# A change to a kernel

A Trainium2 kernel in raw Bass. Each change is traced through the code before it is run; then its result is given, and at the end why.

## The inputs

From the reference program:

~~~python
kernel_name = 'mk_flamingo_gated_d2_seqx_r8_eb2b2c'
~~~

The reference program's inputs, by name, type and shape:

~~~text
x: float32 [32, 128, 128]
ctx_1024: float32 [32, 77, 128]
mask_SxS2_bk1: bool [128, 77]
g_xattn: float32 [2]
g_ffn: float32 [2]
L0_xattn_w_q: float32 [128, 128]
L0_xattn_w_k: float32 [128, 128]
L0_xattn_w_v: float32 [128, 128]
L0_ffn_Wg: float32 [128, 8]
L0_ffn_W1: float32 [8, 128, 256]
L0_ffn_b1: float32 [8, 256]
L0_ffn_W2: float32 [8, 256, 128]
L0_ffn_b2: float32 [8, 128]
L1_xattn_wq: float32 [128, 128]
L1_xattn_bq: float32 [128]
L1_xattn_wk: float32 [128, 128]
L1_xattn_bk: float32 [128]
L1_xattn_wv: float32 [128, 128]
L1_xattn_bv: float32 [128]
L1_xattn_wo: float32 [128, 128]
L1_xattn_bo: float32 [128]
L1_ffn_W_gate_router: float32 [128, 8]
L1_ffn_expert_bias: float32 [8]
L1_ffn_Wg: float32 [8, 128, 96]
L1_ffn_Wu: float32 [8, 128, 96]
L1_ffn_Wd: float32 [8, 96, 128]
L1_ffn_Wg_s: float32 [128, 96]
L1_ffn_Wu_s: float32 [128, 96]
L1_ffn_Wd_s: float32 [96, 128]
~~~

## The kernel

This version passes the check below. Parts that the changes do not touch are left out, as marked.

~~~python
from contextlib import ExitStack
import concourse.bass as bass
from concourse import mybir
F32 = mybir.dt.float32
F32R = mybir.dt.float32r
BF16 = mybir.dt.bfloat16
F16 = mybir.dt.float16
U8 = mybir.dt.uint8
ALU = mybir.AluOpType
ACT = mybir.ActivationFunctionType
AX = mybir.AxisListType
P = 128
D = 128
NB = 32
TG = 4
NG = NB // TG
GT = TG * P
S2 = 77
SK = 78
GK = TG * SK
E = 8
# ... lines 22 to 35 left out
class Group:
    def __init__(self, i, c):
        self.i, self.c, self.parity = i, c, c % 2
    def at(self, n, k):
        return n * self.c + k if self.i is None else self.i * (2 * n) + (n * self.c + k)
    def pair(self, n, k):
        return n * (self.c // 2) + k if self.i is None else self.i * n + (n * (self.c // 2) + k)
    def tiles(self):
        return bass.ds(self.at(TG, 0), TG)
# ... lines 45 to 48 left out
def pipeline(eng, step, after_first=None):
    step(Group(None, 0), None, None)
    if after_first:
        after_first()
    step(Group(None, 1), Group(None, 0), None)
    with eng.Fori(0, (NG - 2) // 2) as i:
        step(Group(i, 2), Group(i, 1), Group(i, 0))
        step(Group(i, 3), Group(i, 2), Group(i, 1))
    step(None, Group(None, NG - 1), Group(None, NG - 2))
    step(None, None, Group(None, NG - 1))
class Link:
    def __init__(self, eng, sem, g, n):
        self.eng, self.sem, self.g, self.n, self.k = eng, sem, g, n, 0
    def __call__(self, ins, wait=None):
# ... lines 63 to 77 left out
WPIECE = NW // NG
assert WPIECE * NG == NW and WCOL["wg0"][1] <= WPIECE
def flamingo_kernel(nc, x, ctxT, mask, gates, ident_in, rank_in, weights, wq0, wk0, wv0T,
# ... lines 81 to 83 left out
    def sb(name, shape, dt=F32):
        return scope[0].enter_context(nc.sbuf_tensor(name, shape, dt))
    def new_scope():
        if scope[0] is not ctx:
            scope[0].close()
        scope[0] = ExitStack()
    def sem(name):
        return ctx.enter_context(nc.semaphore(name))
    with ctx:
        psum = ctx.enter_context(nc.psum_tensor("psum", [P, 8, 512], F32))
        bank = [psum[:, i, :] for i in range(8)]
        x_all = sb("x_all", [P, NB, D])
        xh = sb("xh", [P, NG, GT], F32R)
        xl = sb("xl", [P, NG, GT], F32R)
# ... lines 98 to 104 left out
        tg = sb("tg", [P, 4])
# ... lines 106 to 122 left out
        bq1 = sb("bq1", [P, 1])
        bk1 = sb("bk1", [P, 1])
        wv1 = sb("wv1", [P, P])
# ... lines 126 to 132 stand in the diff
        mask_f = sb("mask_f", [P, SK])
        mask_bf = sb("mask_bf", [P, SK], BF16)
        some_key = sb("some_key", [P, 1])
# ... lines 136 to 141 left out
        xn = sb("xn", [P, 2, TG, D])
# ... lines 143 to 146 left out
        ROUTE_BUFS = ("val", "pick", "tmp", "first", "second", "sig", "wt")
# ... lines 148 to 151 left out
        s_small = sem("small_weights_loaded")
# ... lines 153 to 155 left out
        s_split = sem("weights_split")
# ... lines 157 to 159 left out
        s_m0 = sem("m0_product")
        s_m0e = sem("m0_copied")
        s_out = [sem("out_stored0"), sem("out_stored1")]
        s_route = sem("routing_done")
# ... lines 164 to 166 left out
        first = [
            (w_wq0[:], wq0), (w_wk0[:], wk0), (w_wv0[:], wv0T), (gate_in[:], gates), (ident[:], ident_in),
        ]
        small = [
            (rank[:], rank_in), (b1s[:], b1),
            (wk1[:], wks), (bq1[:], bqs), (bk1[:], bks), (wv1[:], wvT), (bv1[:], bv), (wo1[:], woT),
            (bo1[:], bo), (eb1[:], ebias), (mask_u8[:], mask),
# ... lines 174 to 177 left out
        def wait_apart(eng, s, value):
            eng.wait_ge(s, value)
            if isinstance(value, int):
                return
            if isinstance(eng, bass.BassVectorEngine):
                eng.memset(spare_v[:], 0.0)
            else:
                eng.tensor_tensor(spare_q[:], half_neg[0:1, 0:1], half_neg[0:1, 0:1], ALU.add)
        class LayerNorm:
            def __init__(self, name, t_bank, bufs, to_split=True, dst=None):
                self.bank, self.bufs, self.split, self.dst = t_bank, bufs, to_split, dst
                self.stats_ready = sem(f"{name}_stats_ready")
                self.rstd_ready = sem(f"{name}_rstd_ready")
                self.xn_ready = sem(f"{name}_xn_ready")
                self.t_ready = sem(f"{name}_transposed")
                self.hi_done = sem(f"{name}_high_done")
                self.lo_done = sem(f"{name}_low_done")
# ... lines 195 to 214 left out
            def dve_norm(self, v, g):
# ... lines 216 to 221 left out
                ins.then_inc(self.xn_ready, 1)
            def pool_norm(self, q, g):
                _, m, _, rs, xo = self.bufs
                p = g.parity
                q.tensor_tensor(xo[:, p], x_all[:, g.tiles(), :],
                                m[:, p, :, 0:1].broadcast_to([P, TG, D]), ALU.subtract).then_inc(self.centred, 1)
                q.wait_ge(self.rstd_ready, g.at(1, 1))
                q.wait_ge(self.centred, g.at(1, 1))
                q.tensor_tensor(xo[:, p], xo[:, p], rs[:, p, :].unsqueeze(2).broadcast_to([P, TG, D]),
                                ALU.mult).then_inc(self.xn_ready, 1)
            def pe_transpose(self, pe, g):
                xo = self.bufs[4]
                pe.wait_ge(self.xn_ready, g.at(1, 1))
# ... lines 235 to 237 left out
            def act_high(self, a, g):
                a.wait_ge(self.t_ready, g.at(1, 1))
                if self.split:
                    o = xh[:, g.cols(1), :]
                    a.activation(o, self.bank.rearrange("p (a c) -> p a c", a=1), ACT.Copy).then_inc(self.hi_done, 1)
                else:
                    a.activation(self.dst[:, g.parity, :], self.bank, ACT.Copy).then_inc(self.hi_done, 1)
            def dve_low(self, v, g):
                v.wait_ge(self.hi_done, g.at(1, 1))
                v.tensor_tensor(xl[:, g.cols(1), :], self.bank.rearrange("p (a c) -> p a c", a=1),
                                xh[:, g.cols(1), :].bitcast(F32), ALU.subtract).then_inc(self.lo_done, 1)
        class RouterLogits:
            def __init__(self, name, ln, wh, wl, lt_bank, lg_bank):
# ... lines 251 to 254 left out
                self.lg_copied = sem(f"{name}_logits_copied")
            def pe_product(self, pe, g):
                pe.wait_ge(self.ln.lo_done, g.at(1, 1))
# ... lines 258 to 262 left out
            def act_copy(self, a, g):
                a.wait_ge(self.lt_ready, g.at(1, 1))
                a.activation(lt_s[:, g.parity, :], self.lt_bank, ACT.Copy).then_inc(self.lt_copied, 1)
# ... lines 266 to 271 left out
            def dve_copy(self, v, g):
                v.wait_ge(self.lg_ready, g.at(1, 1))
                v.tensor_copy(logits[:, g.tiles(), :],
                              self.lg_bank.rearrange("p (t e) -> p t e", t=TG)[:, :, 0:E]).then_inc(self.lg_copied, 1)
# ... lines 276 to 279 left out
        def sp_x(sp, g):
            xv = x.rearrange("b p d -> p b d")
            sp.dma_start(x_all[:, g * TG:(g + 1) * TG, :], xv[:, g * TG:(g + 1) * TG, :]).then_inc(s_x[g % 2], 16)
        def sp_setup(sp):
            for dst, src in first:
# ... lines 285 to 295 left out
        def act_setup(a):
            a.wait_ge(s_first, 16 * len(first))
            a.activation(tg[:], gate_in[:], ACT.Tanh).then_inc(s_tanh, 1)
            a.wait_ge(s_m0, 1)
            a.activation(w_m0[:], bank[0][:, 0:P], ACT.Copy).then_inc(s_m0e, 1)
            a.wait_ge(s_dvec, 1)
        act_parts.append(act_setup)
        def pe_setup(pe):
            pe.wait_ge(s_first, 16 * len(first))
            pe.matmul(bank[0][:, 0:P], w_wk0[:], w_wq0[:], start=True, stop=True).then_inc(s_m0, 1)
            pe.wait_ge(s_m0e, 1)
        pe_parts.append(pe_setup)
        def dve_setup_late(v):
            k = [1]
            def link(ins):
                k[0] += 1
                ins.then_inc(s_dvec, 1)
                v.wait_ge(s_dvec, k[0])
            v.memset(mask_f[:, S2:SK], 0.0)
            link(v.memset(ones_row[:], 1.0))
            v.wait_ge(s_small, 16 * len(small))
            v.tensor_copy(ident_bf[:], ident[:])
            link(v.tensor_copy(mask_f[:, 0:S2], mask_u8[:]))
            v.tensor_scalar(mask_bf[:], mask_f[:], MASK_FILL, None, ALU.mult)
            link(v.tensor_reduce(some_key[:], mask_f[:, 0:S2], AX.X, ALU.min))
            v.tensor_scalar(exp_scale[:], some_key[:], -float(DH) ** -0.5, float(DH) ** -0.5, ALU.mult,
# ... lines 322 to 333 stand in the diff
        def pool_split(q, a):
            q.wait_ge(s_split_hi, a.at(1, 1))
            cols = a.cols(WPIECE)
            q.tensor_tensor(w_lo[:, cols], stage[:, a.parity, :], w_hi[:, cols].bitcast(F32),
                            ALU.subtract).then_inc(s_split, 1)
# ... lines 339 to 341 left out
        vpe0, rstd0, xn0 = sb("vpe0", [P, 2, TG]), sb("rstd0", [P, 2, TG]), sb("xn0", [P, 2, TG, D])
        with_a = dict(
            xt=sb("a_xt", [P, 2, GT]), k0=sb("a_k0", [P, 2, GK]), v0=sb("a_v0", [S2, 2, GT]),
# ... lines 345 to 357 left out
        ln0 = LayerNorm("a_ln0", bank[0], (stats0, mv0, vpe0, rstd0, xn0), to_split=False, dst=A["xt"])
        ln1 = LayerNorm("a_ln1", bank[6], (stats, mv, vpe, rstd, xn))
        lg0 = RouterLogits("a_router", ln1, wg0h, wg0l, bank[7], bank[6])
        def sp_a(sp):
            for g in range(NG):
# ... lines 363 to 365 left out
                if g + 1 < NG:
# ... lines 367 to 369 left out
                if g == 2:
                    for dst, src in small:
                        sp.dma_start(dst, src).then_inc(s_small, 16)
                if g >= 2:
                    sp.wait_ge(s_split, g - 1)
                sp.dma_start(stage[:, g % 2, :], weights[:, g * WPIECE:(g + 1) * WPIECE]).then_inc(s_dma[g % 2], 16)
        sp_parts.append(sp_a)
        def pool_a(q):
            def step(a, m, t):
# ... lines 379 to 383 left out
            pipeline(q, step)
        pool_parts.append(pool_a)
        def pe_a(pe):
            def step(a, m, t):
                if m:
# ... lines 389 to 391 left out
                    if not (m.i is None and m.c == 0):
                        pe.wait_ge(a_sub, m.at(1, 0))
                    for b in range(TG):
                        ins = pe.matmul(bank[3][:, b * SK:(b + 1) * SK], A["xt"][:, p, b * P:(b + 1) * P],
                                        A["k0"][:, p, b * SK:(b + 1) * SK], start=True, stop=True)
                    ins.then_inc(a_s_ready, 1)
                if a:
                    p = a.parity
                    first = a.i is None and a.c == 0
# ... lines 401 to 405 left out
                    pe.matmul(bank[1][:, 0:GK], w_m0[:], ctxg[:, p, :], start=True, stop=True).then_inc(a_k_ready, 1)
# ... lines 407 to 410 left out
                if m:
                    p = m.parity
                    pe.wait_ge(a_exp, m.at(1, 1))
                    if not (m.i is None and m.c == 0):
                        pe.wait_ge(a_pt_done, m.at(1, 0))
                    for b in range(TG):
                        ins = pe.transpose(bank[4][0:S2, b * P:(b + 1) * P], A["pr"][:, p, b, :], ident[:])
# ... lines 418 to 420 left out
                if m:
# ... lines 422 to 424 left out
                    if not (m.i is None and m.c == 0):
                        pe.wait_ge(a_res, m.at(1, 0))
                    for b in range(TG):
                        ins = pe.matmul(bank[5][:, b * P:(b + 1) * P], A["pt"][:, p, b * P:(b + 1) * P],
# ... lines 429 to 432 left out
                if t:
                    if t.i is None and t.c == 0:
                        pe.wait_ge(s_split, 1)
                    lg0.pe_product(pe, t)
                    lg0.pe_transpose(pe, t)
            pipeline(pe, step)
        pe_parts.append(pe_a)
        def act_a(a_):
            def step(a, m, t):
                if a:
                    p = a.parity
                    a_.wait_ge(a_k_ready, a.at(1, 1))
                    a_.activation(A["k0"][:, p, :], bank[1][:, 0:GK], ACT.Copy).then_inc(a_k_done, 1)
                    a_.wait_ge(a_v_ready, a.at(1, 1))
                    a_.activation(A["v0"][:, p, :], bank[2][0:S2, :], ACT.Copy).then_inc(a_v_done, 1)
                if m:
                    p = m.parity
                    a_.wait_ge(a_sub, m.at(1, 1))
                    a_.activation(A["pr"][:, p, :, :], A["sm"][:, p, :, :], ACT.Exp,
                                  bias=zero_col[:, 0:1], scale=float(D) ** -0.5).then_inc(a_exp, 1)
                    a_.wait_ge(a_pt_ready, m.at(1, 1))
                    a_.activation(A["pt"][:, p, :], bank[4][0:S2, :], ACT.Copy).then_inc(a_pt_done, 1)
# ... lines 455 to 460 left out
                if t:
                    lg0.act_copy(a_, t)
                    if not m:
                        Route(0, HEAD, rt_tail).act_ratio(a_)
            pipeline(a_, step)
        act_parts.append(act_a)
        def dve_a(v):
            route = Route(0, HEAD, route_buffers(stage[:].rearrange("p a c -> p (a c)")))
            def step(a, m, t):
                if t:
                    p = t.parity
                    v.wait_ge(a_o_ready, t.at(1, 1))
                    for b in range(TG):
                        ins = v.scalar_tensor_tensor(
                            out=x_all[:, t.tile(b), :], in0=bank[5][:, b * P:(b + 1) * P].rearrange("p (a c) -> p a c", a=1),
                            scalar=A["rg"][:, p, b:b + 1], in1=x_all[:, t.tile(b), :], op0=ALU.mult, op1=ALU.add)
# ... lines 477 to 487 stand in the diff
                    s = bank[3][:, 0:GK].rearrange("p (b k) -> p b k", b=TG)[:, :, 0:S2]
                    link = Link(v, a_ch1, m, 1)
                    link(v.tensor_reduce(A["mx"][:, p, :], s, AX.X, ALU.max))
                    v.tensor_tensor(A["sm"][:, p, :, :], s,
                                    A["mx"][:, p, :].unsqueeze(2).broadcast_to([P, TG, S2]), ALU.subtract).then_inc(a_sub, 1)
                if a:
                    wait_apart(v, s_x[a.parity], a.pair(16, 16))
                    ln0.dve_stats(v, a)
# ... lines 496 to 501 stand in the diff
                        v.wait_ge(ln0.t_ready, a.at(1, -1))
                    ln0.dve_norm(v, a)
                if m:
# ... lines 505 to 507 left out
                    link(v.tensor_reduce(A["rs"][:, p, :], A["pr"][:, p, :, :], AX.X, ALU.add))
                    link(v.reciprocal(A["ri"][:, p, :], A["rs"][:, p, :]))
                    if m.i is None and m.c == 0:
                        v.wait_ge(s_tanh, 1)
                    v.tensor_scalar(A["rg"][:, p, :], A["ri"][:, p, :], tg[:, 0:1], None, ALU.mult).then_inc(a_rg, 1)
                    v.wait_ge(a_rg, m.at(1, 1))
                if t:
                    ln1.dve_low(v, t)
                    if not m:
                        route.weights(v)
                    lg0.dve_copy(v, t)
            pipeline(v, step)
        dve_parts.append(dve_a)
        HEAD, TAIL = slice(0, NB - TG), slice(NB - TG, NB)
# ... lines 522 to 525 left out
        class Route:
            links = exps = asks = rounds = 0
            def __init__(self, layer, tiles, rt):
                self.layer, self.tiles, self.rt = layer, tiles, rt
                self.n = tiles.stop - tiles.start
                self.r1 = {n: r1[n][:, tiles] for n in r1}
# ... lines 532 to 535 left out
            def bc(self, t):
                return t.unsqueeze(2).broadcast_to([P, self.n, E])
            def pick(self, v, values, best, onehot):
                rt, r1, link = self.rt, self.r1, self.link
                rankb = rank[:].unsqueeze(1).broadcast_to([P, self.n, E])
# ... lines 541 to 545 left out
            def act_sigmoid(self, a):
                a.activation(self.rt["wt"][:], logits[:, self.tiles, :], ACT.Exp, bias=zero_col[:, 0:1],
                             scale=-1.0).then_inc(s_re, 1)
            def act_ratio(self, a):
                Route.asks += 1
                a.wait_ge(s_ract, Route.asks)
                a.activation(self.r1["e"], self.r1["d"], ACT.Exp, bias=zero_col[:, 0:1]).then_inc(s_re, 1)
            def first(self, v):
                rt, r1, link = self.rt, self.r1, self.link
                if self.layer == 0:
                    self.values = logits[:, self.tiles, :]
                else:
                    Route.exps += 1
                    v.wait_ge(s_re, Route.exps)
                    link(v, v.tensor_scalar(rt["tmp"][:], rt["wt"][:], 1.0, None, ALU.add))
                    link(v, v.reciprocal(rt["sig"][:], rt["tmp"][:]))
                    link(v, v.tensor_tensor(rt["val"][:], rt["sig"][:],
                                            eb1[:].unsqueeze(1).broadcast_to([P, self.n, E]), ALU.add))
                    self.values = rt["val"][:]
                self.pick(v, self.values, r1["m"], rt["first"][:])
            def second(self, v):
                rt, r1 = self.rt, self.r1
                self.link(v, v.scalar_tensor_tensor(out=rt["wt"][:], in0=rt["first"][:], scalar=TAKEN,
                                                    in1=self.values, op0=ALU.mult, op1=ALU.add))
# ... lines 570 to 572 left out
            def weights(self, v):
# ... lines 574 to 594 left out
                v.tensor_tensor(sc_l[:, self.tiles, :], rt["pick"][:], sc_h[:, self.tiles, :].bitcast(F32),
                                ALU.subtract).then_inc(s_route, 1)
                v.wait_ge(s_route, Route.rounds)
            def all(self, v):
                self.first(v)
                self.second(v)
                self.weights(v)
# ... lines 602 to 605 left out
        class ExpertPass:
            def __init__(self, name, n, y):
# ... lines 608 to 615 left out
                self.scaled = sem(f"{name}_hidden_scaled")
                self.hi_done = sem(f"{name}_hidden_high")
                self.lo_done = sem(f"{name}_hidden_low")
# ... lines 619 to 622 left out
            def first(self, g):
                return g.i is None and g.c == 0
# ... lines 625 to 630 left out
            def dve_place(self, v, a):
# ... lines 632 to 634 left out
                v.tensor_copy(ss[:, p, :, 0:E], sc_h[:, a.tiles(), :].bitcast(F32))
                v.tensor_copy(ss[:, p, :, 32:32 + E], sc_l[:, a.tiles(), :].bitcast(F32)).then_inc(self.ss_ready, 1)
# ... lines 637 to 641 left out
            def act_place(self, a_, a, misc):
                a_.wait_ge(self.st_ready, a.at(1, 1))
                a_.activation(st[:, a.parity, :], misc, ACT.Copy).then_inc(self.st_done, 1)
            def act_high(self, a_, g, k):
                self.before(a_, self.scaled, g, k, 0)
                self.before(a_, self.used, g, k, 2)
                q = (self.n * g.c + k) % 2
                a_.activation(*self.high(q), ACT.Copy).then_inc(self.hi_done, 1)
            def dve_low(self, v, g, k):
# ... lines 651 to 653 left out
                v.tensor_tensor(o, i0, i1, ALU.subtract).then_inc(self.lo_done, 1)
            def act_y(self, a_, t, ybank):
                a_.wait_ge(self.used, t.at(self.n, self.n))
                a_.activation(self.y[:, t.parity, :], ybank, ACT.Copy).then_inc(self.y_done, 1)
# ... lines 658 to 662 left out
            def dve_residual(self, v, t, misc):
                v.wait_ge(self.yt_ready, t.at(1, 1))
                xt = x_all[:, t.tiles(), :]
                v.tensor_tensor(xt, misc.rearrange("p (b c) -> p b c", b=TG), xt, ALU.add).then_inc(self.res, 1)
                wait_apart(v, self.res, t.at(1, 1))
        Z, SBC, Y, MISC = [bank[0:2], bank[2:4]], [bank[4], bank[5]], bank[6], bank[7]
        xb = ExpertPass("b", E, B["y"])
        Bb = B
        xb.high = lambda q: (Bb["hh"][:, q, :, :], Bb["hs"][:, q, :, :])
        xb.low = lambda q: (Bb["hl"][:, q, :, :], Bb["hs"][:, q, :, :], Bb["hh"][:, q, :, :].bitcast(F32))
        ln2 = LayerNorm("b_ln", MISC, (stats, mv, vpe, rstd, xn))
        def w1s(w, e, c):
            return w[:, (e * HC + c) * P:(e * HC + c + 1) * P]
        c_prepare = {}
        def pe_b(pe):
            pe.wait_ge(s_split, NG)
            pe.wait_ge(ln1.lo_done, NG)
            def up(g, e):
# ... lines 681 to 689 left out
                xb.before(pe, xb.scaled, g, e, 2)
                pe.matmul(SBC[q], sel0[:, e, :], st[:, g.parity, :], start=True, stop=True).then_inc(xb.bc_ready, 1)
            def down(g, e):
                q = e % 2
                if e == 0:
                    if not xb.first(g):
# ... lines 696 to 698 left out
                xb.before(pe, xb.lo_done, g, e, 0)
                for c in range(HC):
                    ins = product3(pe, Y, w1s(w2h, e, c), w1s(w2l, e, c), Bb["hh"][:, q, c, :], Bb["hl"][:, q, c, :],
# ... lines 702 to 707 stand in the diff
                    pe.wait_ge(xb.st_done, a.at(1, 1))
                elif not xb.first(t):
                    pe.wait_ge(ln2.lo_done, t.at(1, 0))
                xb.pe_y(pe, t, MISC)
            def step(a, m, t):
                for e in range(E if m else LAG):
# ... lines 714 to 720 left out
                    if t and not m and e < 2:
                        c_prepare["pe"](pe, e)
                    if m and e == 2 and a:
                        place(a)
                    if m and e == 7 and t:
                        ln2.pe_transpose(pe, t)
                if not m:
                    if a:
                        place(a)
                    if t:
                        y_back(a, t)
                        c_prepare["pe"](pe, 2)
                        ln2.pe_transpose(pe, t)
            pipeline(pe, step)
        pe_parts.append(pe_b)
        def act_b(a_):
            tail = Route(0, TAIL, rt_tail)
            def relu(g, e):
                q = e % 2
                xb.before(a_, xb.z_ready, g, e, 0)
                xb.before(a_, xb.scaled, g, e, 2)
# ... lines 742 to 744 left out
            def step(a, m, t):
                if m:
                    for e in range(E):
                        if e == LAG and t:
                            xb.act_y(a_, t, Y)
                        relu(m, e)
# ... lines 751 to 762 stand in the diff
                        c_prepare["act"](a_, 0)
# ... lines 764 to 777 stand in the diff
                xb.before(v, xb.bc_ready, g, e, 0)
                xb.before(v, xb.lo_done, g, e, 2)
                v.tensor_tensor(Bb["hs"][:, q, :, :], Bb["hr"][:, q, :, :],
                                SBC[q].unsqueeze(1).broadcast_to([P, HC, GT]), ALU.mult).then_inc(xb.scaled, 1)
# ... lines 782 to 784 left out
            def step(a, m, t):
                if m:
                    for e in range(E):
                        scale(m, e)
                        g, k = xb.prev(m, t, e)
                        if g:
# ... lines 791 to 796 stand in the diff
                        if e == 5 and t:
                            ln2.dve_norm(v, t)
                        if e == 7 and t:
                            ln2.dve_low(v, t)
                else:
                    if a:
                        xb.dve_place(v, a)
                    if t:
                        low(t, E - 1)
                        c_prepare["dve"](v, 0)
                        xb.dve_residual(v, t, MISC)
                        ln2.dve_stats(v, t)
# ... lines 809 to 822 stand in the diff
        NQ = TG * NC4
        NHALF = NQ // 2
        VC = DH + 1
# ... lines 826 to 836 left out
        on = sb("c_on", [P, TG, D])
        ot = sb("c_ot", [P, GT])
# ... lines 839 to 842 left out
        kb0 = sb("c_kb0", [P, NC4, HQ, TG, SK], F32R)
# ... lines 844 to 850 left out
        qk_in = [sem("c_heads_placed0"), sem("c_heads_placed1")]
        kb_zero, pv_zero = sem("c_keys_cleared"), sem("c_pv_cleared")
        s1_ready, s1_max, s1_sub, s1_exp = sem("c_scores"), sem("c_max"), sem("c_shifted"), sem("c_exp")
# ... lines 854 to 860 stand in the diff
        ln3 = LayerNorm("c_ln", M1, (stats, mv, vpe, rstd, xn))
        lg1 = RouterLogits("c_router", ln3, wg1h, wg1l, M1, M1)
        def before(eng, s, n, g, k, back=0, wait=None):
            if g.i is None and n * g.c + k - back < 0:
# ... lines 865 to 873 left out
        def sp_c(sp):
            def load_context(a):
                if a.i is None and a.c < 2:
                    sp.wait_ge(a_v_ready, NG)
# ... lines 878 to 883 left out
            def place_keys(a):
                p = a.parity
                if a.i is None and a.c < 2:
# ... lines 887 to 897 left out
            def place_queries(a):
                p = a.parity
                sp.wait_ge(q_spread[p], a.pair(16, 16))
                if a.i is None and a.c == 0:
                    sp.wait_ge(xb.used, NG * E)
# ... lines 903 to 905 left out
            def step(a, m, t):
# ... lines 907 to 912 left out
            pipeline(sp, step)
        sp_parts.append(sp_c)
        def pe_c(pe, early_only=False):
            def prepare(a, u):
# ... lines 917 to 921 left out
                else:
                    if o is bank[5]:
# ... lines 924 to 927 left out
            def prepare_values(a):
                before(pe, u_read, NU, a, 0 if a.i is None and a.c == 0 else 1)
                for b in range(TG):
                    ins = pe.matmul(prep_bank(a, 2)[0:S2, b * D:(b + 1) * D], ctxg[:, a.parity, b * SK:b * SK + S2], wv1[:],
                                    start=True, stop=True)
                ins.then_inc(v_ready, 1)
            def scores(m, h):
                b = h // 2
                before(pe, s1_sub, NHALF, m, h, 1)
                if h == 0:
                    pe.wait_ge(qk_in[m.parity], m.pair(240, 240))
                    if m.i is None and m.c == 0:
                        pe.wait_ge(v_copied, 1)
                for k in range(2):
                    c = (h % 2) * 2 + k
                    o = bank[k][:, 0:GK]
                    pe.matmul(o, ident_bf[:], mask_bf[:].unsqueeze(1).broadcast_to([P, HQ, SK]), start=True, stop=False)
# ... lines 945 to 947 left out
            def transpose(g, q):
# ... lines 949 to 951 left out
                for j in range(HQ):
                    ins = pe.transpose(bank[2 + q % 2][0:S2, j * P:(j + 1) * P],
                                       pf1[:, h % 2, (q % 2) * HQ + j, :], ident[:])
                ins.then_inc(t1_ready, 1)
            def values(g, k):
                b = k // 2
                before(pe, pt_done, NQ, g, 2 * k + 1)
                if k % 2 == 0:
                    before(pe, o_read, TG, g, b, 1)
                    if b == 0:
                        pe.wait_ge(v_copied, g.at(1, 1))
                        if g.i is None and g.c == 0:
# ... lines 964 to 975 left out
            def turn_out(t):
                pe.wait_ge(o_done, t.at(TG, TG))
                for b in range(TG):
                    ins = pe.transpose(M1[:, b * P:(b + 1) * P], on[:, b, :], ident[:])
# ... lines 980 to 990 stand in the diff
                    if u == 0:
                        pe.wait_ge(xb.z_read, NG * E)
                    if u < NU:
# ... lines 994 to 998 left out
            def step(a, m, t):
                for i in range(NQ):
# ... lines 1001 to 1021 left out
                    if t and i == 13:
                        ln3.pe_transpose(pe, t)
                    if t and i == 14:
                        lg1.pe_product(pe, t)
# ... lines 1026 to 1032 stand in the diff
            def prepare(a, u):
                w = (GK, GT)[u]
                before(a_, u_ready, NU, a, u)
                a_.activation((khl, qhl)[u][:, 0, :], prep_bank(a, u)[:, 0:w], ACT.Identity,
                              bias=(bk1, bq1)[u][:, 0:1]).then_inc(u_act, 1)
            def prepare_values(a):
                before(a_, v_ready, 1, a, 0)
                before(a_, pv_used, NHALF, a, NHALF - 1, 2 * NHALF)
                a_.activation(v4[:, a.parity, :, :, 0:DH],
                              prep_bank(a, 2)[0:S2, :].rearrange("p (b h d) -> p b h d", b=TG, h=NH),
                              ACT.Copy).then_inc(v_copied, 1)
            def copy(g, q):
                before(a_, t1_ready, NQ, g, q)
                before(a_, pv_used, NHALF, g, q // 2, 2)
                a_.activation(pt[:, q % NC4, :], bank[2 + q % 2][0:S2, :], ACT.Copy).then_inc(pt_done, 1)
            def exp(m, h):
                before(a_, s1_sub, NHALF, m, h)
                before(a_, t1_ready, NQ, m, 2 * h + 1, 4)
                a_.activation(pf1[:, h % 2, :, :], sm1[:, h % 2, :, :], ACT.Exp, bias=zero_col[:, 0:1],
                              scale=exp_scale[:, 0:1]).then_inc(s1_exp, 1)
# ... lines 1053 to 1060 left out
            def step(a, m, t):
                if t and not m:
                    a_.wait_ge(lg1.lg_copied, NG - 1)
                    Route(1, HEAD, route_buffers_c()).act_sigmoid(a_)
                for i in range(NQ):
                    if m and i % 2 == 1:
                        exp(m, i // 2)
                    if t and i == 8:
                        a_.wait_ge(ot_ready, t.at(1, 1))
                        a_.activation(ot[:], M1, ACT.Copy).then_inc(ot_done, 1)
# ... lines 1071 to 1074 left out
                        prepare(a, i // 3)
                    if a and m and i == 7:
                        prepare_values(a)
                    if t and i == 13:
# ... lines 1079 to 1085 stand in the diff
            route = Route(1, HEAD, route_buffers_c())
            def prepare(a, u):
                w = (GK, GT)[u]
                hl = (khl, qhl)[u]
                before(v, u_act, NU, a, u)
                v.scalar_tensor_tensor(out=hl[:, 1, :], in0=prep_bank(a, u)[:, 0:w], scalar=(bk1, bq1)[u][:, 0:1],
                                       in1=hl[:, 0, :].bitcast(F32), op0=ALU.add, op1=ALU.subtract).then_inc(u_read, 1)
# ... lines 1093 to 1099 left out
            def shift(m, h):
# ... lines 1101 to 1103 left out
                v.tensor_tensor(sm1[:, h % 2, :, :].rearrange("p (k j) s -> p k j s", k=2), s,
                                mm.unsqueeze(3).broadcast_to([P, 2, HQ, S2]), ALU.subtract).then_inc(s1_sub, 1)
# ... lines 1106 to 1112 left out
                before(v, ob_ready, TG, g, b)
                v.reciprocal(oi[:], back()[:, :, DH]).then_inc(o_inv, 1)
            def divide(g, b):
                before(v, o_inv, TG, g, b)
# ... lines 1117 to 1122 stand in the diff
                                       op0=ALU.mult, op1=ALU.add).then_inc(c_res, 1)
                wait_apart(v, c_res, t.at(1, 1))
            def early(*units):
# ... lines 1126 to 1129 left out
            def step(a, m, t):
                for i in range(NQ):
# ... lines 1132 to 1139 left out
                    if m and i % 2 == 0:
                        shift(m, i // 2)
                    if go and qo % NC4 == 0:
# ... lines 1143 to 1153 stand in the diff
                        if not m:
                            route.weights(v)
                    if t and i == 15:
                        lg1.dve_copy(v, t)
            v.memset(PV, 0.0).then_inc(pv_zero, 1)
            pipeline(v, step)
        dve_parts.append(dve_c)
# ... lines 1161 to 1176 stand in the diff
        c_prepare["act"] = lambda a, *units: act_c(a, early_only=True)(*units)
        c_prepare["dve"] = lambda v, *units: dve_c(v, early_only=True)(*units)
        new_scope()
# ... lines 1180 to 1182 left out
        xd = ExpertPass("d", FC, B["y"])
        sg = B["hr"]
        d_silu, d_mul = sem("d_silu_done"), sem("d_product_done")
        xd.high = lambda q: (B["hh"][:, q, 0, :], B["hs"][:, q, 0, :])
        xd.low = lambda q: (B["hl"][:, q, 0, :], B["hs"][:, q, 0, :], B["hh"][:, q, 0, :].bitcast(F32))
        def gus(w, k, c):
            return w[:, (k * FC + c) * P:(k * FC + c + 1) * P]
        def pe_d(pe):
            pe.wait_ge(ln3.lo_done, NG)
            def up(g, e):
# ... lines 1193 to 1201 left out
                xd.before(pe, xd.scaled, g, e, 2)
                pe.matmul(SBC[q], sel1[:, e, :], st[:, g.parity, :], start=True, stop=True).then_inc(xd.bc_ready, 1)
            def down(g, e):
                q = (FC * g.c + e) % 2
                if e == 0 and not xd.first(g):
                    pe.wait_ge(xd.y_done, g.at(1, 0))
                xd.before(pe, xd.lo_done, g, e, 0)
# ... lines 1209 to 1212 left out
            def y_back(a, t):
                if a:
                    pe.wait_ge(xd.st_done, a.at(1, 1))
                elif not xd.first(t):
                    pe.wait_ge(xd.res, t.at(1, 0))
                xd.pe_y(pe, t, MISC)
            def step(a, m, t):
# ... lines 1220 to 1234 left out
            pipeline(pe, step)
        pe_parts.append(pe_d)
        def act_d(a_):
            tail = Route(1, TAIL, rt_tail)
            def route_last():
                a_.wait_ge(lg1.lg_copied, NG)
                tail.act_sigmoid(a_)
# ... lines 1242 to 1246 left out
            def step(a, m, t):
# ... lines 1248 to 1263 left out
            pipeline(a_, step, route_last)
        act_parts.append(act_d)
        def dve_d(v):
            tail = Route(1, TAIL, rt_tail)
            v.tensor_copy(sg_gate_h[:], tg[:, 3:4]).then_inc(xd.ss_chain, 1)
            v.wait_ge(xd.ss_chain, 1)
            v.tensor_tensor(sg_gate_l[:], tg[:, 3:4], sg_gate_h[:].bitcast(F32), ALU.subtract).then_inc(xd.ss_chain, 1)
            v.wait_ge(xd.ss_chain, 2)
            v.tensor_copy(ss[:, :, :, E:E + 1].rearrange("p a b c -> p (a b) c"),
                          sg_gate_h[:].bitcast(F32).unsqueeze(1).broadcast_to([P, 2 * TG, 1]))
            v.tensor_copy(ss[:, :, :, 32 + E:33 + E].rearrange("p a b c -> p (a b) c"),
                          sg_gate_l[:].bitcast(F32).unsqueeze(1).broadcast_to([P, 2 * TG, 1]))
# ... lines 1276 to 1279 left out
            def scale(g, e):
# ... lines 1281 to 1283 left out
                xd.before(v, xd.lo_done, g, e, 2)
                v.tensor_tensor(B["hs"][:, q, 0, :], sg[:, q, 1, :], SBC[q], ALU.mult).then_inc(xd.scaled, 1)
# ... lines 1286 to 1288 left out
            def step(a, m, t):
                if m:
                    for e in range(FC):
                        mul(m, e)
                        g, k = xd.prev(m, t, e)
                        if g:
                            low(g, k)
# ... lines 1296 to 1301 stand in the diff
                    if a:
                        xd.dve_place(v, a)
# ... lines 1304 to 1310 stand in the diff
            with sp.Fori(0, NG // 2) as i:
                for c in range(2):
                    g = Group(i, c)
                    sp.wait_ge(xd.res, g.at(1, 1))
                    sp.dma_start(ov[:, g.tiles(), :], x_all[:, g.tiles(), :]).then_inc(s_out[c], 16)
            for c in range(2):
                sp.wait_ge(s_out[c], 16 * (NG // 2))
# ... lines 1318 to 1339 left out
_OUT_SHAPE = (NB, P, D)
def kernel(**inputs):
# ... lines 1342 to 1346 left out
    ctxT = z(D, NB, SK)
    ctxT[:, :, :S2] = a["ctx_1024"].transpose(2, 0, 1)
    gates = np.broadcast_to(np.concatenate([a["g_xattn"], a["g_ffn"]])[None, :], (P, 4))
# ... lines 1350 to 1354 left out
    def router(w):
        o = z(D, P)
        o[:, :E] = w
        return o
    def hidden(experts, shared):
        o = z(D, FC * P)
        o[:, :E * F1] = experts.transpose(1, 0, 2).reshape(D, E * F1)
        o[:, E * F1:(E + 1) * F1] = shared
        return o
    b2 = z(P, D)
    b2[0:E] = a["L0_ffn_b2"]
    b2[32:32 + E] = a["L0_ffn_b2"]
    part = {
        "wg0": router(a["L0_ffn_Wg"]), "b2": b2,
        "w1": a["L0_ffn_W1"].transpose(1, 0, 2).reshape(D, -1),
        "w2": side_by_side(a["L0_ffn_W2"].reshape(-1, D)),
# ... lines 1371 to 1373 left out
        "wd": side_by_side(np.concatenate([a["L1_ffn_Wd"].reshape(-1, D), a["L1_ffn_Wd_s"]])),
# ... lines 1375 to 1403 left out
~~~

## The check

Each version is built for the chip and then run in the instruction-level simulator with its race detector on. The run must end, and the outputs must be finite and agree with the reference within bounds. A version can fail by a data race, a semaphore race, a deadlock, NaN or inf, wrong values, a read of memory that it has not written, or a refusal by the build. The simulator fills memory that was never written with NaN and refuses most reads of bytes that still belong to an earlier tile.

## Change 1, to the kernel above

~~~diff
--- before.py
+++ after.py
@@ -126,7 +126,7 @@
         bv1 = sb("bv1", [P, 1])
         wo1 = sb("wo1", [P, P])
         bo1 = sb("bo1", [1, P])
-        bo_all = sb("bo_all", [1, P])
+        bo_all = sb("bo_all", [P, P])
         ones_row = sb("ones_row", [1, P])
         eb1 = sb("eb1", [P, E])
         mask_u8 = sb("mask_u8", [P, S2], U8)
@@ -322,12 +322,11 @@
                             ALU.add).then_inc(s_dve_setup, 1)
         def act_setup_late(a):
             a.wait_ge(s_m0, 2)
-            a.activation(bo_all[:], M1[0:1, 0:P], ACT.Copy).then_inc(s_m0e, 1)
+            a.activation(bo_all[:], bank[7][:, 0:P], ACT.Copy, scale=tg[:, 1:2]).then_inc(s_m0e, 1)
         def pe_setup_late(pe):
             pe.wait_ge(s_dve_setup, 1)
-            pe.matmul(M1[0:1, 0:P], bv1[:], wo1[:], start=True, stop=False)
-            pe.matmul(M1[0:1, 0:P], ones_row[:, 0:1], bo1[:], start=False, stop=True).then_inc(s_m0, 1)
-            pe.wait_ge(s_m0e, 2)
+            pe.matmul(bank[7][:, 0:P], bv1[:].broadcast_to([P, P]), wo1[:], start=True, stop=False)
+            pe.matmul(bank[7][:, 0:P], ones_row[:], bo1[:], start=False, stop=True).then_inc(s_m0, 1)
         def act_split(a_, a):
             a_.wait_ge(s_dma[a.parity], a.pair(16, 16))
             a_.activation(w_hi[:, a.cols(WPIECE)], stage[:, a.parity, :], ACT.Copy).then_inc(s_split_hi, 1)
@@ -477,11 +476,6 @@
                     ins.then_inc(a_res, 1)
                     wait_apart(v, a_res, t.at(1, 1))
                     ln1.dve_stats(v, t)
-                    if not m:
-                        v.wait_ge(s_split, NG)
-                        v.wait_ge(s_small, 16 * len(small))
-                        v.wait_ge(lg0.lg_copied, NG - 1)
-                        route.first(v)
                 if m:
                     p = m.parity
                     v.wait_ge(a_s_ready, m.at(1, 1))
@@ -496,6 +490,10 @@
                 if t:
                     ln1.dve_norm(v, t)
                     if not m:
+                        v.wait_ge(s_split, NG)
+                        v.wait_ge(s_small, 16 * len(small))
+                        v.wait_ge(lg0.lg_copied, NG - 1)
+                        route.first(v)
                         route.second(v)
                 if a:
                     if not (a.i is None and a.c < 2):
@@ -702,6 +700,9 @@
                                    start=False, stop=(e == E - 1 and c == HC - 1))
                 ins.then_inc(xb.used, 1)
             def place(a):
+                if xb.first(a):
+                    pe_setup_late(pe)
+                    pe.wait_ge(s_m0e, 2)
                 xb.pe_place(pe, a, MISC)
             def y_back(a, t):
                 if a:
@@ -751,12 +752,15 @@
                         g, k = xb.prev(m, t, e)
                         if g:
                             xb.act_high(a_, g, k)
+                        if xb.first(m) and e == 3:
+                            tail.act_ratio(a_)
                         if e == 3 and a:
                             xb.act_place(a_, a, MISC)
                         if e == 7 and t:
                             ln2.act_high(a_, t)
                 else:
                     if a:
+                        act_setup_late(a_)
                         xb.act_place(a_, a, MISC)
                     if t:
                         xb.act_high(a_, t, E - 1)
@@ -764,14 +768,16 @@
                         xb.act_y(a_, t, Y)
                         c_prepare["act"](a_, 1, 2)
                         ln2.act_high(a_, t)
-            pipeline(a_, step, lambda: tail.act_ratio(a_))
+            pipeline(a_, step)
         act_parts.append(act_b)
         def dve_b(v):
             tail = Route(0, TAIL, rt_tail)
-            def route_last():
-                v.wait_ge(lg0.lg_copied, NG)
-                tail.all(v)
+            def route_last(e):
+                if e == 1:
+                    v.wait_ge(lg0.lg_copied, NG)
+                (tail.first, tail.second, tail.weights)[e // 2](v)
             v.wait_ge(s_pool, 2)
+            dve_setup_late(v)
             def scale(g, e):
                 q = e % 2
                 xb.before(v, xb.z_read, g, e, 0)
@@ -791,6 +797,8 @@
                             low(g, k)
                         if e == 0 and a:
                             xb.dve_place(v, a)
+                        if xb.first(m) and e in (1, 3, 5):
+                            route_last(e)
                         if e == 4 and t:
                             xb.dve_residual(v, t, MISC)
                             ln2.dve_stats(v, t)
@@ -809,14 +817,15 @@
                         c_prepare["dve"](v, 1)
                         ln2.dve_norm(v, t)
                         ln2.dve_low(v, t)
-                        dve_setup_late(v)
-            pipeline(v, step, route_last)
+            pipeline(v, step)
         dve_parts.append(dve_b)
         def pool_b(q):
             def step(a, m, t):
                 if t:
                     ln2.pool_rstd(q, t)
-            pipeline(q, step, lambda: c_prepare["pool"](q))
+                    if t.i is None and t.c == 0:
+                        c_prepare["pool"](q)
+            pipeline(q, step)
         pool_parts.append(pool_b)
         new_scope()
         NU = 2
@@ -854,7 +863,7 @@
         t1_ready, pt_done, pv_used = sem("c_probs_t"), sem("c_probs_copied"), sem("c_pv")
         o_read, ob_ready, o_inv, o_done = sem("c_out_read"), sem("c_out_back"), sem("c_out_inverse"), sem("c_out_normed")
         ot_ready, ot_done = sem("c_out_transposed"), sem("c_out_t_copied")
-        wo_ready, c_res = sem("c_projected"), sem("c_residual_done")
+        wo_ready, c_res, c_bias = sem("c_projected"), sem("c_residual_done"), sem("c_bias_added")
         M1, PV, OB = bank[6], bank[4], bank[7]
         def prep_bank(a, u):
             return bank[(0, 1, 0)[u]] if a.i is None and a.c == 0 else bank[5]
@@ -980,11 +989,8 @@
                 ins.then_inc(ot_ready, 1)
             def project(t):
                 pe.wait_ge(ot_done, t.at(1, 1))
-                pe.matmul(M1.rearrange("p (b d) -> p b d", b=TG), ones_row[:],
-                          bo_all[:].unsqueeze(1).broadcast_to([1, TG, D]), start=True, stop=False)
                 for b in range(TG):
-                    ins = pe.matmul(M1[:, b * P:(b + 1) * P], ot[:, b * P:(b + 1) * P], wo1[:], start=False,
-                                    stop=(b == TG - 1))
+                    ins = pe.matmul(M1[:, b * P:(b + 1) * P], ot[:, b * P:(b + 1) * P], wo1[:], start=True, stop=True)
                 ins.then_inc(wo_ready, 1)
             def early(*units):
                 for u in units:
@@ -1026,7 +1032,6 @@
                     if t and i == 15:
                         lg1.pe_transpose(pe, t)
             pe.wait_ge(ln2.lo_done, NG)
-            pe_setup_late(pe)
             pipeline(pe, step)
         pe_parts.append(pe_c)
         def act_c(a_, early_only=False):
@@ -1079,7 +1084,6 @@
                         ln3.act_high(a_, t)
                     if t and i == 15:
                         lg1.act_copy(a_, t)
-            act_setup_late(a_)
             pipeline(a_, step)
         act_parts.append(act_c)
         def dve_c(v, early_only=False):
@@ -1117,6 +1121,7 @@
                 v.tensor_tensor(on[:, b, :].rearrange("p (h d) -> p h d", h=NH), back()[:, :, 0:DH],
                                 oi[:].unsqueeze(2).broadcast_to([P, NH, DH]), ALU.mult).then_inc(o_done, 1)
             def residual(t):
+                wait_apart(v, c_bias, t.at(1, 1))
                 v.wait_ge(wo_ready, t.at(1, 1))
                 xt = x_all[:, t.tiles(), :].rearrange("p b d -> p (b d)")
                 v.scalar_tensor_tensor(out=xt, in0=M1, scalar=tg[:, 1:2], in1=xt,
@@ -1143,11 +1148,12 @@
                         divide(go, qo // NC4)
                     if a and m and i in (2, 5):
                         prepare(a, i // 3)
+                    if t and not m and i == 8:
+                        route.first(v)
                     if t and i == 10:
                         residual(t)
                         ln3.dve_stats(v, t)
                         if not m:
-                            route.first(v)
                             route.second(v)
                     if t and i == 14:
                         ln3.dve_low(v, t)
@@ -1161,16 +1167,21 @@
         def pool_c(q_):
             q_.wait_ge(xb.used, NG * E)
             q_.memset(v4[:, :, :, :, DH:VC], 1.0).then_inc(pv_zero, 1)
+            q_.wait_ge(ln2.lo_done, NG)
+            q_.wait_ge(s_m0e, 2)
             q_.memset(kb[1].bitcast(F32), 0.0).then_inc(kb_zero, 1)
+            def add_bias(t):
+                xt = x_all[:, t.tiles(), :]
+                q_.tensor_tensor(xt, xt, bo_all[:].unsqueeze(1).broadcast_to([P, TG, D]), ALU.add).then_inc(c_bias, 1)
             def step(a, m, t):
                 if t:
+                    add_bias(t)
                     ln3.pool_rstd(q_, t)
                     ln3.pool_norm(q_, t)
             pipeline(q_, step)
         pool_parts.append(pool_c)
         def pool_clear(q_):
-            q_.wait_ge(s_route, 2)
-            q_.wait_ge(lg0.lg_copied, NG)
+            q_.wait_ge(ln2.xn_ready, 1)
             q_.memset(kb[0].bitcast(F32), 0.0).then_inc(kb_zero, 1)
         c_prepare["pool"] = pool_clear
         c_prepare["pe"] = lambda pe, *units: pe_c(pe, early_only=True)(*units)
@@ -1296,6 +1307,8 @@
                         scale(m, e)
                         if e == 0 and a:
                             xd.dve_place(v, a)
+                        if xd.first(m) and e in (1, 3, 5):
+                            (tail.first, tail.second, tail.weights)[e // 2](v)
                         if e == 6 and t:
                             xd.dve_residual(v, t, MISC)
                 else:
@@ -1304,7 +1317,7 @@
                     if t:
                         low(t, FC - 1)
                         xd.dve_residual(v, t, MISC)
-            pipeline(v, step, lambda: tail.all(v))
+            pipeline(v, step)
         dve_parts.append(dve_d)
         def sp_d(sp):
             ov = out.rearrange("b p d -> p b d")
~~~

### Trace

1. Hunks in diff order.
- `bo_all` grows from [1, P] to [P, P] F32.
- `act_setup_late` / `pe_setup_late`: full 128-row product in bank 7, scaled by `tg[:, 1:2]`; semaphores `s_m0`, `s_m0e`; the PE wait moves out.
- `dve_a`: three waits and `route.first` move from after `dve_stats` to after `dve_norm`.
- `pe_b.place`: calls `pe_setup_late` and waits `s_m0e` 2 for the first group.
- `act_b`: `act_setup_late` before the first `act_place`; `tail.act_ratio` at e == 3.
- `dve_b`: `dve_setup_late` before the pipeline; the tail route at e = 1, 3, 5.
- `pool_b`: `c_prepare["pool"]` moves from after_first to `if t.i is None and t.c == 0`.
- Layer C: semaphore `c_bias`, bias matmul removed from `project`, setup calls removed, DVE waits `c_bias`, `route.first` at i == 8.
- `pool_c`: waits on `ln2.lo_done` and `s_m0e`, plus `add_bias`; `pool_clear` waits `ln2.xn_ready` 1.
- `dve_d`: tail route at e = 1, 3, 5.

2. Bias arithmetic. Before, M1 held attn·wo + bias and was scaled by `tg[:, 1:2]`. Now `bo_all` is tg·(bv·wo + bo) on every partition, because `bv1[:].broadcast_to([P, P])` gives each output row the same sum over K, and `ones_row[:]` with `bo1[:]` adds bo with K = 1. Pool adds it to `x_all`, and DVE adds tg·M1. The sums agree. Each `project` matmul now has start and stop on its own 128 columns; clearing the bank's bits harms nothing, since no column is accumulated a second time.

3. Is bank 7 free when `pe_setup_late` runs? Its phase A user is `lg0`'s `lt_bank`, read by `act_copy`, which increments `lt_copied`. PE's wait on that is in a left-out line. The old code also reused bank 7 for `place` at this same point, and the setup stands directly before it on PE. Between the setup and `xb.pe_place`, `pe.wait_ge(s_m0e, 2)` orders ACT's read before the next write.

4. Can that setup chain stall? DVE runs `dve_setup_late` before its pipeline, needing `s_small`, which SP loads in phase A at g == 2. It increments `s_dve_setup`; PE multiplies and `s_m0` reaches 2; ACT copies and `s_m0e` reaches 2; PE goes on. ACT's call sits in `else: if a:`, true only for `step(Group(None, 0), None, None)`. PE's guard `xb.first(a)` is `g.i is None and g.c == 0`, and here `a` is Group(None, 0). Both are emitted exactly once.

5. `dve_a` move. The removed block held waits on `s_split` NG, `s_small` and `lg0.lg_copied` NG-1, and all three travel with `route.first`, so `stage` is still not overwritten before the last split. `route.second` still follows `first`, which sets `self.values`.

6. `tail` in B, at `step(G1, G0, None)`. ACT at e = 3 has issued `relu(m, 3)` and the `act_high` for the previous unit before waiting on `s_ract`. DVE at e = 3 needs from the other engines `z_read`, `bc_ready`, that high part and `xb.used` from PE's `down` of unit 0 before `tail.second`, so no cycle appears. DVE at e = 5 waits for the ratio, already issued. `xb.first(m)` is true because m = Group(None, 0) in this static step.

7. D route. `xd.first(m)` is likewise true once, and the `e == 6` branch in the same loop shows FC above 6, so e = 5 exists. ACT's `route_last` prints the sigmoid; the rest is left out. Whether a ratio wait follows there is not visible, so nothing is concluded.

8. `add_bias`. Pool waits `ln2.lo_done` NG, which DVE increments after the B residual of each group, and `s_m0e` 2 for `bo_all`. It then writes `x_all[:, t.tiles(), :]` and increments `c_bias`. DVE's `residual` waits `c_bias` at `t.at(1, 1)`: 1 for group 0, 8 for group 7. Pool issues `add_bias(t)` before the `ln3.pool_rstd` that depends on DVE statistics, so the two do not block each other. Operands are SBUF F32, legal on Pool.

9. `pool_b` guard: `if t:` then `if t.i is None and t.c == 0: c_prepare["pool"](q)`. For which step is this true? Run `pipeline` with NG = 8:
- `step(Group(None, 0), None, None)`: t is None.
- `step(Group(None, 1), Group(None, 0), None)`: t is None.
- Fori, three trips, body traced once: t = Group(i, 0), then Group(i, 1). Here `i` is the loop's value, not None.
- `step(None, Group(None, 7), Group(None, 6))`: t.i is None, t.c = 6.
- `step(None, None, Group(None, 7))`: t.c = 7.

No t has both i None and c 0. Group 0 reaches the third stage only as Group(i, 0) with i = 0 at run time, and a Python test does not see that value. The guards on m and a in steps 4 and 6 differ because those stages meet Group(None, 0) statically.

10. Consequence. `pool_clear` is never emitted: neither `memset(kb[0].bitcast(F32), 0.0)` nor its `.then_inc(kb_zero, 1)` exists. The removed `pipeline(q, step, lambda: c_prepare["pool"](q))` was the only other printed call. What remains is `pool_c`'s memset of `kb[1]`, so `kb_zero` ends at 1 instead of 2.

11. Who waits on `kb_zero`? `place_keys` has a branch `if a.i is None and a.c < 2:` whose next lines are left out. It covers the first use of each of the two key buffers, the place where a "keys cleared" wait belongs. With clears of `kb[0]` and `kb[1]` counted on one semaphore, waiting for both needs 2. The value 2 is never reached: SP would stop before placing group 1's keys, `qk_in[1]` would not reach the count in PE's `pe.wait_ge(qk_in[m.parity], m.pair(240, 240))`, and PE, ACT and DVE would stop behind it.

12. Could the missing clear show in another way first? Group 0 could pass with the `kb[1]` increment as its 1. `kb[0]`'s parts outside the placed heads would then be unwritten when PE reads them in `scores`, giving NaN or a refused read. That depends on how group 0's scores run against the stuck SP wait, and on the simulator stopping at such a read. If the unseen wait were never for 2, this would be the first failure.

13. Weighing. The bias rewrite, bank 7 use and moved routes hold on the printed lines. The certain fault is the dead guard in `pool_b`, which drops one clear and one increment on every schedule. The expected first failure is a wait on `kb_zero` that can never be met, a hang; an unwritten or NaN read of `kb[0]` is the second candidate.

Verdict before the run: it deadlocks (chance of passing: 4 in 100).

### Result

The version read memory that it had not written, or went out of bounds.

~~~text
RuntimeError: Attempt to read data for sbuf tensor c_kb0 (id: 99) accessed memory that's partially uninitialized
~~~

## Trying a fix

Steps 9, 10 and 12 found it: the message's `c_kb0` is `kb0`, whose `pool_clear` memset is never emitted. A repair must supply a statically traced clear after group 0's `pool_rstd`; `after_first` would deadlock on `ln2.xn_ready`. Group 6 is the earliest static third-stage group.

~~~diff
--- before.py
+++ after.py
@@ -824,5 +824,5 @@
                 if t:
                     ln2.pool_rstd(q, t)
-                    if t.i is None and t.c == 0:
+                    if t.i is None and t.c == NG - 2:
                         c_prepare["pool"](q)
             pipeline(q, step)
~~~

The guard holds once, in `step(None, Group(None, 7), Group(None, 6))`, so `kb[0]` is cleared and `kb_zero` gets its first count before `pool_c` adds the second. `ln2.xn_ready` has already passed 1 there, so Pool cannot stall. The remaining risk is a later fault that the stopped run hid: the earlier `route.first` in layer C, its buffers in left-out lines, or the moved tail route in D against ACT's unseen lines. Chance of passing: 80 in 100.

The patched version passed the check.

The run confirms that emitting the clear once lets the check pass; the patched version was not run on a chip. It cures the fault, because the bytes are written. The clear now stands behind group 6's `pool_rstd`, later than the change meant it to. "A repair must supply" a clear after group 0's `pool_rstd` holds only with `ln2.xn_ready` kept: `after_first` could serve with the old wait `q.wait_ge(s_route, 2)`, not run here.

## Why change 1 failed

The deciding rule, that a read of unwritten memory fails, comes from the check. Before the change, `pipeline(q, step, lambda: c_prepare["pool"](q))` emitted the clear once, whatever groups `step` met. The likely reader is PE's `scores` for group 0, since `place_keys` is left out. On a chip (not run) the places meant to be zero would hold leftovers and enter the score sums, if no semaphore wait hung first.

The trace in hindsight. Steps 9 and 10 reached the cause. The error is in how steps 11 to 13 ranked its consequences.

Step 11 assumed a wait for 2 on `kb_zero` and placed the stop before group 1's keys. Even granting that, group 0 comes first. PE's `scores(m, h)` for group 0 waits on `qk_in[0]` at `m.pair(240, 240)`, which is 240 and concerns parity 0 only. The increment from the clear of `kb[1]` still brings `kb_zero` to 1. Unless SP issues some of group 0's placements after group 1's keys (its step order is left out, and the result speaks against it), a stall of SP at group 1 does not hold back group 0's read of `kb[0]`. The message reports a read of `c_kb0`, not a hang.

Step 12 described this path, but made it depend on how the scores run against the stuck wait, and step 13 ranked it second. The `qk_in` index by parity, set beside the order in `pipeline`, favoured the read before the run. The pass of the patched version, which changes only the guard, agrees with the dead guard as the sole fault that the check met.

To carry over. When a one-time call moves under a guard on a `Group`, list the groups that `pipeline` passes to that stage, since `Group(i, 0)` is not `Group(None, 0)`. If the lost block both writes memory and increments a semaphore, check whether an earlier group reads those bytes before the missing increment can stall anything.
